# A change to a kernel

A Trainium2 kernel in Tile. Each change is traced through the code before it is run; then its result is given, and at the end why.

## The inputs

From the reference program:

~~~python
kernel_name = 'mk_adj_preln_d2_adj_512_87f22c'
def setup_inputs(seed: int = 0):
    np.random.seed(seed)
    _w = jnp.asarray
    def _rec_inputs():
        import jax
        import jax.numpy as jnp
        _gk = jax.random.key(seed)
        x = -0.0002928 + 1 * jax.random.normal(jax.random.fold_in(_gk, 1), (64, 256, 512), jnp.float32)
        _w = (1.0 + jnp.arange(256, dtype=jnp.float32)) ** -0.5
        _w = _w / _w.mean()
        _pij = jnp.clip(0.015625 * _w[:, None] * _w[None, :], 0.0, 1.0)
        _a = jax.random.uniform(jax.random.fold_in(_gk, 2), (64, 256, 256)) < _pij
        adj = _a
        return x, adj
    x, adj = _rec_inputs()
    def _L0_gnn_setup():
        import jax, jax.numpy as jnp
        import numpy as np
        QUERY_DIM = 512
        HEADS = 4
        DIM_HEAD = 64
        INNER = HEADS * DIM_HEAD
        B, N = (4, 2048)
        key = jax.random.key(seed)
        ks = jax.random.split(key, 6)
        s = 1.0 / np.sqrt(QUERY_DIM)
        x = jax.random.normal(ks[0], (B, N, QUERY_DIM), dtype=jnp.float32)
        adjacency_mask = jax.random.randint(ks[1], (B, N, N), 0, 2) > 0
        Wq = jax.random.normal(ks[2], (QUERY_DIM, INNER), dtype=jnp.float32) * s
        Wk = jax.random.normal(ks[3], (QUERY_DIM, INNER), dtype=jnp.float32) * s
        Wv = jax.random.normal(ks[4], (QUERY_DIM, INNER), dtype=jnp.float32) * s
        Wo = jax.random.normal(ks[5], (INNER, QUERY_DIM), dtype=jnp.float32) * (1.0 / np.sqrt(INNER))
        bo = jnp.zeros((QUERY_DIM,), dtype=jnp.float32)
        return {'x': x, 'adjacency_mask': adjacency_mask, 'Wq': Wq, 'Wk': Wk, 'Wv': Wv, 'Wo': Wo, 'bo': bo}
    _L0_gnn_all = _L0_gnn_setup()
    _L0_gnn_in = {k: v for k, v in _L0_gnn_all.items() if k in ('Wq', 'Wk', 'Wv', 'Wo', 'bo', )}
    del _L0_gnn_all
    def _L1_gnn_setup():
        import jax, jax.numpy as jnp
        import numpy as np
        EMB = 512
        HEADS = 8
        HEAD_DIM = 64
        INNER = HEADS * HEAD_DIM
        B, S = (2, 2048)
        SCALE = HEAD_DIM ** (-0.5)
        MIN_SCORE = -1000000000.0
        LN_EPS = 1e-05
        key = jax.random.key(seed)
        ks = jax.random.split(key, 6)
        x = jax.random.normal(ks[0], (B, S, EMB), dtype=jnp.float32)
        graph_mask = jax.random.uniform(ks[1], (B, S, S)) < 0.05
        gamma = jnp.ones((EMB,), jnp.float32)
        beta = jnp.zeros((EMB,), jnp.float32)
        w_qkv = jax.random.normal(ks[2], (3 * INNER, EMB), jnp.float32) * EMB ** (-0.5)
        w_out = jax.random.normal(ks[3], (EMB, INNER), jnp.float32) * INNER ** (-0.5)
        b_out = jnp.zeros((EMB,), jnp.float32)
        return {'x': x, 'graph_mask': graph_mask, 'gamma': gamma, 'beta': beta, 'w_qkv': w_qkv, 'w_out': w_out, 'b_out': b_out}
    _L1_gnn_all = _L1_gnn_setup()
    _L1_gnn_in = {k: v for k, v in _L1_gnn_all.items() if k in ('gamma', 'beta', 'w_qkv', 'w_out', 'b_out', )}
    del _L1_gnn_all
    return {
        "x": x,
        "adj": adj,
        "L0_gnn_Wq": _L0_gnn_in["Wq"],
        "L0_gnn_Wk": _L0_gnn_in["Wk"],
        "L0_gnn_Wv": _L0_gnn_in["Wv"],
        "L0_gnn_Wo": _L0_gnn_in["Wo"],
        "L0_gnn_bo": _L0_gnn_in["bo"],
        "L1_gnn_gamma": _L1_gnn_in["gamma"],
        "L1_gnn_beta": _L1_gnn_in["beta"],
        "L1_gnn_w_qkv": _L1_gnn_in["w_qkv"],
        "L1_gnn_w_out": _L1_gnn_in["w_out"],
        "L1_gnn_b_out": _L1_gnn_in["b_out"],
    }
~~~

## The kernel

This version passes the check below. Parts that the changes do not touch are left out, as marked.

~~~python
from contextlib import ExitStack
import concourse.bass as bass
import concourse.tile as tile
from concourse import mybir
from concourse.masks import make_identity
from concourse._compat import with_exitstack
FP = mybir.dt.float32
BF = mybir.dt.bfloat16
U8 = mybir.dt.uint8
I32 = mybir.dt.int32
AF = mybir.ActivationFunctionType
ALU = mybir.AluOpType
EPS = 1e-5
BIG = 1e30
SMAX = 3e38
LIMIT = 1e20
@with_exitstack
def general_path(
    ctx: ExitStack,
    tc: tile.TileContext,
    x: bass.AP,
    adj: bass.AP,
# ... lines 23 to 33 left out
):
    nc = tc.nc
    P = 128
    B, N, D = x.shape
    DH = 64
    G = 2
    NIC = N // P
    NT = G * NIC
    T = G * N
    NC = D // P
    I0 = wq.shape[1]
    I1 = w_out.shape[1]
    PR0, PR1 = I0 // P, I1 // P
    SCALE = DH ** -0.5
    const = ctx.enter_context(tc.tile_pool(name="gconst", bufs=1))
    io = ctx.enter_context(tc.tile_pool(name="gio", bufs=1))
    act = ctx.enter_context(tc.tile_pool(name="gact", bufs=1))
    sm = ctx.enter_context(tc.tile_pool(name="gsm", bufs=2))
    stat = ctx.enter_context(tc.tile_pool(name="gstat", bufs=2))
    ps_sc = ctx.enter_context(tc.tile_pool(name="gps_sc", bufs=3, space=bass.MemoryType.PSUM))
    ps_pt = ctx.enter_context(tc.tile_pool(name="gps_pt", bufs=2, space=bass.MemoryType.PSUM))
    ps_mm = ctx.enter_context(tc.tile_pool(name="gps_mm", bufs=3, space=bass.MemoryType.PSUM))
    ident = const.tile([P, P], FP, name="ident")
    make_identity(nc, ident)
    offdiag = const.tile([P, NIC, N], FP, name="offdiag")
# ... lines 59 to 63 left out
    mhalf = const.tile([P, NT], FP, name="mhalf")
    nc.gpsimd.memset(mhalf, -0.5)
    wqkv0 = const.tile([P, NC, 3, I0], FP, name="wqkv0")
    for k, w in enumerate((wq, wk, wv)):
        nc.scalar.dma_start(wqkv0[:, :, k, :], w.rearrange("(c p) o -> p c o", p=P))
    wo0 = const.tile([P, PR0, D], FP, name="wo0")
    nc.scalar.dma_start(wo0, wo.rearrange("(c p) o -> p c o", p=P))
    def row(v, name):
        t = const.tile([P, D], FP, name=name)
        nc.scalar.dma_start(t, bass.AP(tensor=v.tensor, offset=v.offset, ap=[[0, P], [1, D]]))
        return t
    bo_b = row(bo, "bo_b")
    bout_b = row(b_out, "bout_b")
    gb = const.tile([P, 2, NC], FP, name="gb")
    wqkv1 = const.tile([P, NC, 3 * I1], FP, name="wqkv1")
    wo1 = const.tile([P, PR1, D], FP, name="wo1")
    def late_weights():
        gbr = const.tile([2 * NC, P], FP, name="gbr")
        nc.scalar.dma_start(gbr[:NC], gamma.rearrange("(c p) -> c p", p=P))
        nc.scalar.dma_start(gbr[NC:], beta.rearrange("(c p) -> c p", p=P))
        pg = ps_mm.tile([P, 2, NC], FP, name="mm")
        nc.tensor.transpose(pg.rearrange("p a c -> p (a c)"), gbr, ident[:2 * NC, :2 * NC])
        nc.vector.tensor_copy(gb, pg)
        for src, dst in ((w_qkv, wqkv1), (w_out, wo1)):
            rows, nin = src.shape[0] // P, src.shape[1] // P
            for r0 in range(0, rows, 4):
                wr = act.tile([P, 4, src.shape[1]], FP, name="wr", tag=("h1", "oT1")[r0 // 4 % 2])
                nc.scalar.dma_start(wr, src[r0 * P:(r0 + 4) * P].rearrange("(r p) i -> p r i", p=P))
                for c in range(nin):
                    pw = ps_mm.tile([P, 4 * P], FP, name="mm")
# ... lines 94 to 98 left out
    def moments(src, name):
        mv = stat.tile([P, NT, 2], FP, name=name)
        for t in range(NT):
            bs = stat.tile([P, 6], FP, name="bs")
            nc.vector.bn_stats(bs, src[:, t, :])
            nc.vector.bn_aggr(mv[:, t, :], bs)
        return mv
    def rsqrt(var, name):
        r = stat.tile([P, NT], FP, name=name)
        nc.gpsimd.tensor_tensor(r, var, mhalf, ALU.pow)
        return r
    def center_scale(dst, src, mv, r):
        for t in range(NT):
            nc.vector.tensor_scalar(
                dst[:, t, :], src[:, t, :], mv[:, t, 0:1], r[:, t:t + 1],
                op0=ALU.subtract, op1=ALU.mult,
            )
    def transposed(h, name, evacuate):
        hT = act.tile([P, NC, T], FP, name=name)
        for c in range(NC):
            ph = ps_mm.tile([P, T], FP, name="mm")
            for t in range(NT):
                nc.tensor.transpose(ph[:, t * P:(t + 1) * P], h[:, t, c * P:(c + 1) * P], ident)
            evacuate(hT[:, c, :], ph, c)
        return hT
    def project(hT, w, inner, lyr):
        pairs = inner // P
        qT = act.tile([P, pairs, T], FP, name=f"qT{lyr}")
        kT = act.tile([P, pairs, T], FP, name=f"kT{lyr}")
        v = act.tile([P, NT, inner], FP, name=f"v{lyr}")
        for pr in range(pairs):
            for k, dst in ((0, qT), (1, kT)):
                pp = ps_mm.tile([P, T], FP, name="mm")
# ... lines 132 to 137 left out
        for t in range(NT):
            pv = ps_mm.tile([P, T], FP, name="mm")
# ... lines 140 to 146 left out
    def probs(qT, kT, neg, g, pr):
        sc = [ps_sc.tile([P, NIC, N], FP, name="sc") for _ in range(2)]
# ... lines 149 to 156 left out
        pm = sm.tile([P, 2, NIC, N], FP, name="pm")
        st = stat.tile([P, 3, 2, NIC], FP, name="st")
# ... lines 159 to 176 left out
    def weigh(pm, v, oT, g, pr):
        pT = sm.tile([P, 2, NIC, N], FP, name="pT")
        for e in range(2):
            pp = ps_pt.tile([P, NIC, N], FP, name="pt")
# ... lines 181 to 186 left out
        po = ps_mm.tile([P, T], FP, name="mm")
# ... lines 188 to 195 left out
    def attend(qkv, neg, pairs, lyr):
        qT, kT, v = qkv
        oT = act.tile([P, pairs, T], FP, name=f"oT{lyr}")
# ... lines 199 to 208 left out
    def combine(oT, w, pairs, res):
        for t in range(NT):
            po = ps_mm.tile([P, T], FP, name="mm")
            for pr in range(pairs):
                nc.tensor.matmul(
                    po[:, :D], oT[:, pr, t * P:(t + 1) * P], w[:, pr, :],
                    start=(pr == 0), stop=(pr == pairs - 1),
                )
            nc.vector.tensor_tensor(res[:, t, :], po[:, :D], res[:, t, :], ALU.add)
    def prepare(xt, ad):
        n0 = io.tile([P, NT, N], FP, name="n0")
        nc.gpsimd.tensor_scalar(n0, ad, -1.0, BIG, op0=ALU.add, op1=ALU.mult)
        n1 = io.tile([P, NT, N], FP, name="n1")
# ... lines 222 to 226 left out
        ve = stat.tile([P, NT], FP, name="ve0")
        nc.vector.tensor_scalar(ve, mv[:, :, 1], EPS, None, op0=ALU.add)
        h = act.tile([P, NT, D], FP, name="h0")
# ... lines 230 to 232 left out
        hT = transposed(
            h, "hT0", lambda d, p, c: nc.scalar.activation(d, p, AF.Relu)
        )
        qkv = project(hT, lambda c, k: wqkv0[:, c, k, :], I0, 0)
        return n0, n1, qkv
    def layer1_front(x1):
        mv = moments(x1, "mv1")
        ge = act.tile([P, NT, D], FP, name="h1")
# ... lines 241 to 245 left out
        ve = stat.tile([P, NT], FP, name="ve1")
# ... lines 247 to 252 left out
    def layer1_project(ge):
        hT = transposed(
            ge, "hT1",
            lambda d, p, c: nc.vector.tensor_scalar(
                d, p, gb[:, 0, c:c + 1], gb[:, 1, c:c + 1], op0=ALU.mult, op1=ALU.add
            ),
        )
        return project(hT, lambda c, k: wqkv1[:, c, k * I1:(k + 1) * I1], I1, 1)
    late_weights()
    with tc.For_i(0, B, G) as first:
        graphs = bass.ds(first, G)
        xt = io.tile([P, NT, D], FP, name="xt")
        nc.sync.dma_start(xt, x[graphs].rearrange("g (t p) d -> p (g t) d", p=P))
        ad = io.tile([P, NT, N], U8, name="ad")
        nc.sync.dma_start(ad, adj[graphs].rearrange("g (t p) j -> p (g t) j", p=P))
        n0, n1, qkv0 = prepare(xt, ad)
        oT0 = attend(qkv0, n0, PR0, 0)
        combine(oT0, wo0, PR0, xt)
        qkv1 = layer1_project(layer1_front(xt))
        oT1 = attend(qkv1, n1, PR1, 1)
# ... lines 273 to 293 left out
):
    nc = tc.nc
    P = 128
    B, N, D = x.shape
    DH = 64
    G = 2
    NSTEP = B // G
    NIC = N // P
    NT = G * NIC
    T = G * N
    NC = D // P
    I0 = wq.shape[1]
    I1 = w_out.shape[1]
    PR0, PR1 = I0 // P, I1 // P
    SCALE = DH ** -0.5
    const = ctx.enter_context(tc.tile_pool(name="const", bufs=1))
    io = ctx.enter_context(tc.tile_pool(name="io", bufs=2))
    act = ctx.enter_context(tc.tile_pool(name="act", bufs=1))
    sm = ctx.enter_context(tc.tile_pool(name="sm", bufs=2))
    stat = ctx.enter_context(tc.tile_pool(name="stat", bufs=4))
    dram = ctx.enter_context(tc.tile_pool(name="dram", bufs=2, space=bass.MemoryType.DRAM))
    ps_sc = ctx.enter_context(tc.tile_pool(name="ps_sc", bufs=4, space=bass.MemoryType.PSUM))
    ps_mm = ctx.enter_context(tc.tile_pool(name="ps_mm", bufs=1, space=bass.MemoryType.PSUM))
    ctx.enter_context(tc.manual_schedule(engines={mybir.EngineType.PE, mybir.EngineType.DVE, mybir.EngineType.Activation, mybir.EngineType.Pool}))
    banks, held = ["m0", "m1", "m2", "m3"], set()
    def mm_tile(shape, dt=FP, hold=False):
        tag = next(b for b in banks if b not in held)
        banks.remove(tag)
        banks.append(tag)
        if hold:
            held.add(tag)
        return ps_mm.tile(shape, dt, name="mm", tag=tag)
    identb = const.tile([P, P], BF, name="identb")
    nc.vector.tensor_copy(identb, ident)
    offdiag = const.tile([P, G, P], BF, name="offdiag")
    for g in range(G):
        nc.vector.tensor_scalar(offdiag[:, g, :], ident, -1.0, 1.0, op0=ALU.mult, op1=ALU.add)
    ones = const.tile([P, 32], FP, name="ones")
    nc.vector.memset(ones, 1.0)
    mhalf = const.tile([P, NT], FP, name="mhalf")
    nc.gpsimd.memset(mhalf, -0.5)
    NB = 7
    A_OF = {(0, 0): 0, (0, 1): 1, (1, 0): 2, (1, 1): 3}
    B_OF = ((0, 8, 7), (1, 3, 1))
    PRODUCT = {1: (0, 0), 2: (1, 1), 3: (6, 2), 4: (3, 6), 5: (2, 3), 6: (4, 4), 7: (5, 5)}
    def weight_sum(eng, w, i):
        n, a, b, op = (
            (5, 0, 2, ALU.subtract), (2, 2, 3, ALU.add), (4, 2, 0, ALU.subtract), (6, 1, 4, ALU.subtract),
        )[i]
        eng.tensor_tensor(w[:, n], w[:, a], w[:, b], op)
    def act_sums0(b, eng=nc.gpsimd):
        eng.tensor_tensor(b[:, 3], b[:, 7], b[:, 0], ALU.subtract)
    def act_sums1(b, eng=nc.gpsimd):
        eng.tensor_tensor(b[:, 4], b[:, 2], b[:, 3], ALU.subtract)
        eng.tensor_tensor(b[:, 5], b[:, 2], b[:, 7], ALU.subtract)
        eng.tensor_tensor(b[:, 6], b[:, 1], b[:, 4], ALU.subtract)
    H0, H1, HD = I0 // 2, I1 // 2, D // 2
    HC, HP1 = NC // 2, PR1 // 2
    wqk0 = const.tile([P, NB, HC, 2, H0], FP, name="wqk0")
    wv0 = const.tile([P, NC, I0], FP, name="wv0")
    wo0 = const.tile([P, PR0, D], FP, name="wo0")
    wqkv1 = const.tile([P, NB, HC, 3, H1], FP, name="wqkv1")
    wo1 = const.tile([P, NB, HP1, HD], FP, name="wo1")
    bo_b = const.tile([P, D], FP, name="bo_b")
    bout_b = const.tile([P, D], FP, name="bout_b")
    gb = const.tile([P, 2, NC], FP, name="gb")
    def first_weights():
        for i in range(2):
            for k, w in enumerate((wq, wk)):
                nc.sync.dma_start(
                    wqk0[:, 2 * i:2 * i + 2, :, k, :].rearrange("p j c o -> p (j c) o"),
                    w[:, i * H0:(i + 1) * H0].rearrange("(c p) o -> p c o", p=P),
                )
        nc.scalar.dma_start(wv0, wv.rearrange("(c p) o -> p c o", p=P))
        nc.scalar.dma_start(wo0, wo.rearrange("(c p) o -> p c o", p=P))
        for v, t in ((bo, bo_b), (b_out, bout_b)):
            nc.scalar.dma_start(t, bass.AP(tensor=v.tensor, offset=v.offset, ap=[[0, P], [1, D]]))
        gbr = sm.tile([2 * NC, P], FP, name="gbr", tag="inv", bufs=1)
        nc.scalar.dma_start(gbr[:NC], gamma.rearrange("(c p) -> c p", p=P))
        nc.scalar.dma_start(gbr[NC:], beta.rearrange("(c p) -> c p", p=P))
        return gbr
    def gamma_beta(gbr):
        pg = mm_tile([P, 2, NC])
        nc.tensor.transpose(pg.rearrange("p a c -> p (a c)"), gbr, ident[:2 * NC, :2 * NC])
        nc.vector.tensor_copy(gb, pg)
    def weight_loads():
        pair = act.tile([P, 2, 4, D], FP, name="wr", tag="oT1")
        blocks = [
            pair[:, 0], pair[:, 1],
            act.tile([P, 4, D], FP, name="wr", tag="v1"), io.tile([P, 4, D], FP, name="wr", tag="xt"),
        ]
        for n, wr in enumerate(blocks):
            src, r0 = (w_qkv, 4 * n) if n < 3 else (w_out, 0)
            nc.scalar.dma_start(wr, src[r0 * P:(r0 + 4) * P].rearrange("(r p) i -> p r i", p=P))
        return blocks
    def weight_block(wr, n, c):
        pw = mm_tile([P, 4 * P])
        for r in range(4):
            nc.tensor.transpose(pw[:, r * P:(r + 1) * P], wr[:, r, c * P:(c + 1) * P], ident)
        for i in range(2):
            blk = A_OF[i, c // HC]
            dst = wqkv1[:, blk, c % HC, n, :] if n < 3 else wo1[:, blk, c % HC, :]
            copy = nc.vector.tensor_copy if i == 0 and c % 2 == 0 else nc.scalar.copy
            copy(dst, pw[:, i * H1:(i + 1) * H1])
    S = [dict() for _ in range(NSTEP)]
    def load_h(s):
        h = act.tile([P, NT, D], FP, name="h")
        src = x[s * G:(s + 1) * G].rearrange("g (t p) d -> p (g t) d", p=P)
        if s == 0:
            for t in range(NT):
                nc.sync.dma_start(h[:, t, :], src[:, t, :])
        else:
            nc.sync.dma_start(h, src)
        ad = io.tile([P, NT, N], U8, name="ad", bufs=1)
        nc.sync.dma_start(ad, adj[s * G:(s + 1) * G].rearrange("g (t p) j -> p (g t) j", p=P))
        S[s].update(h=h, ad=ad)
    def load_x(s):
        xt = io.tile([P, NT, D], FP, name="xt")
        nc.sync.dma_start(xt, x[s * G:(s + 1) * G].rearrange("g (t p) d -> p (g t) d", p=P))
        S[s]["xt"] = xt
    def first_bias(s):
        xt = S[s]["xt"]
        for t in range(NT):
            nc.gpsimd.tensor_tensor(xt[:, t, :], xt[:, t, :], bo_b, ALU.add)
    def adjacency_cast(s):
        S[s]["adb"] = act.tile([P, NT, N], BF, name="adb", tag="ab")
        nc.gpsimd.tensor_copy(S[s]["adb"], S[s]["ad"])
    def neighbours(s, g):
        st = S[s]
        if g == 0:
            st["any"] = stat.tile([P, NT], FP, name="any_of", bufs=2)
        rows = slice(g * NIC, (g + 1) * NIC)
        nc.vector.tensor_reduce(
            st["any"][:, rows], st["ad"][:, rows], axis=mybir.AxisListType.X, op=ALU.max
        )
    def spread_neighbours(s):
        row = dram.tile([NT, P], FP, name="row")
        nc.sync.dma_start(row.rearrange("t p -> p t"), S[s]["any"])
        ne = S[s]["ne"] = act.tile([P, T], FP, name="ne")
        nc.sync.dma_start(ne, bass.AP(tensor=row.tensor, offset=row.offset, ap=[[0, P], [1, T]]))
    def adjacency_turn(s):
        adb = S[s]["adb"]
        pa = mm_tile([P, NIC, G, N], BF)
        for g in range(G):
            for kc in range(NIC):
                for ic in range(NIC):
                    nc.tensor.transpose(
                        pa[:, kc, g, ic * P:(ic + 1) * P],
                        adb[:, g * NIC + ic, kc * P:(kc + 1) * P], identb,
                    )
        S[s]["adT"] = act.tile([P, NIC, G, N], BF, name="adT", tag="ab")
        nc.scalar.copy(S[s]["adT"], pa)
    def masks(s):
        st = S[s]
        adT = st["adT"]
        n1 = st["n1"] = act.tile([P, NIC, G, N], BF, name="n1", bufs=3)
        n0 = st["n0"] = act.tile([P, NIC, G, N], BF, name="n0")
        nc.gpsimd.tensor_scalar(n1, adT, -1.0, BIG, op0=ALU.add, op1=ALU.mult)
        for kc in range(NIC):
            nc.gpsimd.tensor_tensor(
                n0[:, kc].rearrange("p g n -> p (g n)"),
                n1[:, kc].rearrange("p g n -> p (g n)"), st["ne"], ALU.mult,
            )
        for kc in range(NIC):
            v = n1[:, kc, :, kc * P:(kc + 1) * P]
            nc.gpsimd.tensor_tensor(v, v, offdiag, ALU.mult)
    def moments(mv, src, t):
        bs = stat.tile([P, 6], FP, name="bs")
        nc.vector.bn_stats(bs, src[:, t, :])
        nc.vector.bn_aggr(mv[:, t, 0:2], bs)
    def row_scales(s, var):
        st = S[s]
        st["r"] = stat.tile([P, NT], FP, name="r", bufs=3)
        st["mr"] = stat.tile([P, NT], FP, name="mr", bufs=3)
        nc.gpsimd.tensor_tensor(st["r"], var, mhalf, ALU.pow)
        nc.gpsimd.tensor_scalar(
            st["mr"], st["mean"][:, :, 0], -1.0, 0.0, op0=ALU.mult, op1=ALU.add
        )
        nc.gpsimd.tensor_tensor(st["mr"], st["mr"], st["r"], ALU.mult)
    def scale_row(s, t):
        h, r, mr = S[s]["h"], S[s]["r"][:, t:t + 1], S[s]["mr"][:, t:t + 1]
        if s == 0 and t % 2:
            nc.vector.tensor_scalar(h[:, t, :], h[:, t, :], r, mr, op0=ALU.mult, op1=ALU.add)
        else:
            nc.scalar.activation(h[:, t, :], h[:, t, :], AF.Identity, bias=mr, scale=r)
    def norm0(s, t):
        st = S[s]
        if t == 0:
            st["mean"] = stat.tile([P, NT, 2], FP, name="mv0", bufs=2)
        moments(st["mean"], st["h"], t)
        if t == NT - 1:
            ve = stat.tile([P, NT], FP, name="ve0", bufs=2)
            nc.gpsimd.tensor_scalar(
                ve, st["mean"][:, :, 1], EPS, 1.0, op0=ALU.add, op1=ALU.mult
            )
            row_scales(s, ve)
    def norm1(s, t):
        st, x1 = S[s], S[s]["xt"]
        if t == 0:
            st["mv"] = stat.tile([P, NT, 3], FP, name="mv1", bufs=2)
            st["mean"] = stat.tile([P, NT, 2], FP, name="mg", bufs=2)
            st["h"] = act.tile([P, NT, D], FP, name="h")
        mv, h = st["mv"], st["h"]
        moments(mv, x1, t)
        nc.scalar.mul(mv[:, t, 2:3], mv[:, t, 0:1], -1.0)
        nc.scalar.activation(h[:, t, :], x1[:, t, :], AF.Relu, bias=mv[:, t, 2:3])
    def second_bias(s, t):
        x1 = S[s]["xt"]
        nc.gpsimd.tensor_tensor(x1[:, t, :], x1[:, t, :], bout_b, ALU.add)
    def norm1_rest(s, t):
        st = S[s]
        mv, mg, h = st["mv"], st["mean"], st["h"]
        moments(mg, h, t)
        if t == NT - 1:
            ve = stat.tile([P, NT], FP, name="ve1", bufs=2)
            nc.gpsimd.tensor_scalar(ve, mv[:, :, 1], EPS, EPS, op0=ALU.add, op1=ALU.mult)
            nc.gpsimd.tensor_tensor(ve, ve, mg[:, :, 1], ALU.add)
            row_scales(s, ve)
    def transpose_h(s, lyr, c):
        st = S[s]
        if c == 0:
            st["hT"] = act.tile([P, NB + 1, HC, N], FP, name="hT")
        ph = mm_tile([P, G, N])
        pv = ph.rearrange("p g n -> p (g n)")
        for t in range(NT):
            nc.tensor.transpose(pv[:, t * P:(t + 1) * P], st["h"][:, t, c * P:(c + 1) * P], ident)
        b0, b1, step = B_OF[c // HC]
        dst = st["hT"][:, b0:b1:step, c % HC, :]
        if lyr == 0:
            nc.scalar.activation(dst, ph, AF.Relu)
        else:
            nc.scalar.activation(
                dst, ph, AF.Identity, bias=gb[:, 1, c:c + 1], scale=gb[:, 0, c:c + 1]
            )
    def evacuate(n, bank, region):
        r11, r12, r21, r22 = region
        add = nc.vector.tensor_tensor
        if n == 1:
            nc.scalar.copy(r21, bank)
        elif n == 6:
            add(r21, bank, r21, ALU.add)
        elif n == 5:
            add(r22, bank, r21, ALU.add)
        elif n == 7:
            add(r22, bank, r22, ALU.add)
        elif n == 2:
            nc.scalar.copy(r11, bank)
        elif n == 3:
            add(r12, bank, r21, ALU.add)
        else:
            add(r21, bank, r21, ALU.add)
    def accumulate(n, bank, region, u, last):
        r11, r12, r21, r22 = region
        add = nc.vector.tensor_tensor
        if n == 1:
            nc.scalar.copy(u, bank)
        elif n == 6:
            add(u, bank, u, ALU.add)
        elif n in (5, 7):
            add(r22, bank, r22, ALU.add)
        elif n == 2:
            add(r11, bank, r11, ALU.add)
        elif n == 4:
            add(r21, bank, r21, ALU.add)
        else:
            add(r12, bank, r12, ALU.add)
        sums = SUM_U_LAST if last else SUM_U
        if n in sums:
            r = region[sums[n]]
            (nc.vector if last else nc.gpsimd).tensor_tensor(r, r, u, ALU.add)
    SUM_U = {7: 3, 3: 1, 4: 2}
    SUM_U_LAST = {6: 1, 7: 3, 4: 2}
    SHARED = {2: 1, 4: 7, 3: 5}
    def bank_of(st, key, n, width):
        if n not in SHARED:
            hold = n in SHARED.values()
            bank = mm_tile([P, 2, width], hold=hold)
            if hold:
                st[key, n] = bank, banks[-1]
            return bank, True
        bank, tag = st.pop((key, SHARED[n]))
        held.remove(tag)
        banks.remove(tag)
        banks.append(tag)
        return bank, False
    def project_qk(s, lyr, a, n):
        st = S[s]
        half, w = (PR0, PR1)[lyr] // 2, (wqk0, wqkv1)[lyr]
        if n == 1:
            for pr in (a, a + half):
                st["qk", lyr, pr] = sm.tile([P, 2, T], FP, name="qk", bufs=3)
        t0, t1 = st["qk", lyr, a], st["qk", lyr, a + half]
        bank, first = bank_of(st, ("qk", a), n, N)
        wa, ba = PRODUCT[n]
        for k in range(2):
            for c in range(HC):
                nc.tensor.matmul(
                    bank[:, k, :], w[:, wa, c, k, a * P:(a + 1) * P], st["hT"][:, ba, c, :],
                    start=first and (k, c) == (0, 0), stop=(k, c) == (1, HC - 1),
                    skip_group_check=True,
                )
        def rest():
            evacuate(n, bank, (t0[:, :, :N], t0[:, :, N:], t1[:, :, :N], t1[:, :, N:]))
            if lyr == 0 and n in (3, 4):
                t = t0 if n == 3 else t1
                nc.gpsimd.tensor_tensor(t[:, 0, :], t[:, 0, :], st["ne"], ALU.mult)
        return rest
    def token_rows(out_tile, width):
        return [
            out_tile[:, j * NIC:(j + 1) * NIC, i * width:(i + 1) * width]
            for i in range(2) for j in range(2)
        ]
    def project_v0(s, t):
        st = S[s]
        if t == 0:
            st["v0"] = act.tile([P, NT, I0], FP, name="v0")
        bank = mm_tile([P, I0])
        for c in range(NC):
# ... lines 612 to 616 left out
            )
        return lambda: nc.scalar.copy(st["v0"][:, t, :], bank)
    def project_v1(s, n):
        st = S[s]
        if n == 1:
            st["v1"] = act.tile([P, NT, I1], FP, name="v1")
        bank, first = bank_of(st, "v", n, H1)
        wa, ba = PRODUCT[n]
        for t in range(NIC):
            for c in range(HC):
                nc.tensor.matmul(
                    bank[:, t, :], st["hT"][:, ba, c, t * P:(t + 1) * P], wqkv1[:, wa, c, 2, :],
                    start=first and (t, c) == (0, 0), stop=(t, c) == (NIC - 1, HC - 1),
                    skip_group_check=True,
                )
        return lambda: evacuate(n, bank, token_rows(st["v1"], H1))
    def combine0(s, t):
        st = S[s]
        bank = mm_tile([P, D])
        for pr in range(PR0):
            nc.tensor.matmul(
                bank, st["oT0"][:, pr, t // NIC, t % NIC * P:(t % NIC + 1) * P], wo0[:, pr, :],
                start=(pr == 0), stop=(pr == PR0 - 1),
            )
        return lambda: nc.vector.tensor_tensor(st["xt"][:, t, :], bank, st["xt"][:, t, :], ALU.add)
    def combine1(s, n):
        st = S[s]
        if n == 1:
            st["u"] = sm.tile([P, NIC, HD], FP, name="u", bufs=1)
        bank, first = bank_of(st, "c", n, HD)
        wa, ba = PRODUCT[n]
        for t in range(NIC):
            for c in range(HP1):
                nc.tensor.matmul(
                    bank[:, t, :], st["oT1"][:, ba, c, t * P:(t + 1) * P], wo1[:, wa, c, :],
                    start=first and (t, c) == (0, 0), stop=(t, c) == (NIC - 1, HP1 - 1),
                    skip_group_check=True,
                )
        return lambda: accumulate(n, bank, token_rows(st["xt"], HD), st["u"], s == NSTEP - 1)
    def store_block(s, i, j):
        rows, cols = slice(j * NIC, (j + 1) * NIC), slice(i * HD, (i + 1) * HD)
        nc.sync.dma_start(
            out[s * G + j, :, cols].rearrange("(t p) d -> p t d", p=P), S[s]["xt"][:, rows, cols]
        )
    def store(s):
        nc.sync.dma_start(
            out[s * G:(s + 1) * G].rearrange("g (t p) d -> p (g t) d", p=P), S[s]["xt"]
        )
    units = [0]
    def scores(s, lyr, pr):
        st = S[s]
        qk = st.pop(("qk", lyr, pr))
        sc = [[ps_sc.tile([P, NIC, N], FP, name="sc") for e in range(2)] for g in range(G)]
        for g in range(G):
# ... lines 671 to 678 left out
        p = [sm.tile([P, G, NIC, N], FP, name="p", bufs=4) for _ in range(2)]
        pd = sm.tile([P, 2, G, N], FP, name="pd", bufs=1)
        st["sc", lyr, pr], st["p", lyr, pr] = sc, (p, pd)
    def mask_scores(s, lyr, pr, g):
        st = S[s]
        sc, (p, pd), neg = st["sc", lyr, pr][g], st["p", lyr, pr], st[f"n{lyr}"]
        for e in range(2):
            nc.vector.tensor_tensor(p[e][:, g], sc[e], neg[:, :, g, :], ALU.add)
    def exponentials(s, lyr, pr, g):
        p, pd = S[s]["p", lyr, pr]
        for e in range(2):
            nc.scalar.activation(p[e][:, g], p[e][:, g], AF.Exp, scale=SCALE)
    def engine_of(s, lyr, pr):
        return nc.vector if (s, lyr) == (NSTEP - 1, 1) and pr in (1, 3) else nc.gpsimd
    def key_halves(s, lyr, pr, e):
        p, pd = S[s]["p", lyr, pr]
        engine_of(s, lyr, pr).tensor_tensor(pd[:, e], p[e][:, :, 0, :], p[e][:, :, 1, :], ALU.add)
    def weigh(s, lyr, pr, first):
        st = S[s]
        p, pd = st.pop(("p", lyr, pr))
        po = ps_sc.tile([P, G, N], FP, name="sc")
        for g in range(G):
            for kc in range(NIC):
                for r0 in range(0, P, 32):
                    nc.tensor.matmul(
                        po[r0:r0 + 32, g, :],
                        st[f"v{lyr}"][:, g * NIC + kc, pr * P + r0:pr * P + r0 + 32],
                        p[r0 // DH][:, g, kc, :], start=(kc == 0), stop=(kc == NIC - 1),
                    )
        if lyr == 0:
            if first:
                st["oT0"] = act.tile([P, PR0, G, N], FP, name="oT0")
            dst = st["oT0"][:, pr]
        else:
            if first:
                st["oT1"] = act.tile([P, NB + 1, HP1, N], FP, name="oT1")
            b0, b1, step = B_OF[pr // HP1]
            dst = st["oT1"][:, b0:b1:step, pr % HP1, :]
        nc.scalar.copy(dst, po)
        sums = mm_tile([P, N])
        for g in range(G):
            for e in range(2):
                r0 = 32 * (2 * g + e)
                nc.tensor.matmul(
                    sums[r0:r0 + 32, :], ones, pd[:, e, g, :], start=True, stop=True
                )
        st["dst", lyr, pr] = dst, sums
    def invert(s, lyr, pr):
        st = S[s]
        dst, sums = st["dst", lyr, pr]
        inv = sm.tile([P, N], FP, name="inv", bufs=1)
        for i in range(2):
# ... lines 731 to 736 left out
        invb = sm.tile([P, G, N], FP, name="invb", bufs=1)
        for g in range(G):
            for e in range(2):
                r0 = 32 * (2 * g + e)
                for d0 in range(e * DH, (e + 1) * DH, 32):
                    queue = nc.scalar if d0 % DH and (s, lyr, pr) == (NSTEP - 1, 1, 3) else nc.sync
                    queue.dma_start(invb[d0:d0 + 32, g, :], inv[r0:r0 + 32, :])
        st["dst", lyr, pr] = dst, invb
    def normalise(s, lyr, pr):
        dst, invb = S[s].pop(("dst", lyr, pr))
        engine_of(s, lyr, pr).tensor_tensor(dst, dst, invb, ALU.mult)
    PERIOD = 6.13
    LAST = 0.001
    events = []
    def at(period, place, fn, *args):
        events.append((period * PERIOD + place, len(events), fn, args))
    def at_dense(period, place, length, fn, *args):
        rest = []
        at(period, place, lambda: rest.append(fn(*args)))
        at(period, place + length - LAST, lambda: rest[0]())
    def at_set(period, place, order, fn, *args):
        for i, n in enumerate(order):
            at_dense(period, place + i / 7, 1 / 7, fn, *args, n)
    SET = (1, 6, 5, 2, 7, 3, 4)
    SETC = (1, 5, 2, 6, 7, 3, 4)
    def visit(period, w, prev, cur):
        w -= 0.0003
        if 0 <= prev[0] < NSTEP:
            at(period, w, weigh, *prev)
            last = prev[:2] == (NSTEP - 1, 1)
            at(period, w + (0.05 if last and prev[2] in (1, 3) else 0), invert, *prev[:3])
            at(period, w + (0.63 if prev[1:3] == (1, 1) else 0.55), normalise, *prev[:3])
        if 0 <= cur[0] < NSTEP:
            at(period, w, scores, *cur)
            at(period, w, mask_scores, *cur, 0)
            at(period, w + 0.05, exponentials, *cur, 0)
            at(period, w + 1 / 7, mask_scores, *cur, 1)
            at(period, w + 0.18, exponentials, *cur, 1)
            at(period, w + 0.2, key_halves, *cur, 0)
            at(period, w + 0.3, key_halves, *cur, 1)
    AT_C0, AT_Q0, AT_V0, AT_H1, AT_C1 = 3.0, 3.57, 4.57, 5.13, 5.131
    for s in range(-1, NSTEP):
        p = s
        if s >= 0:
            visit(p, 0.0, (s + 1, 0, 0, True), (s + 1, 0, 1))
            visit(p, 1.0, (s + 1, 0, 1, False), (s, 1, 0))
        visit(p, 2.0, (s, 1, 0, True), (s, 1, 2))
        visit(p, 3.0, (s, 1, 2, False), (s, 1, 1))
        visit(p, AT_Q0 + 2 / 7, (s, 1, 1, False), (s, 1, 3))
        if s >= 0:
            visit(p, AT_V0, (s, 1, 3, False), (s + 2, 0, 0))
    visit(-2, AT_V0, (-1, 0, 0, True), (0, 0, 0))
    visit(-2, AT_H1, (0, 0, 0, True), (0, 0, 1))
    visit(-2, AT_H1 + 0.67, (0, 0, 1, False), (-1, 0, 0))
    visit(-1, 2.3, (-1, 0, 0, False), (1, 0, 0))
    for s in range(NSTEP):
        p = s - 2
        if s == 1:
            p -= 3.93 / PERIOD
        at(p - 1 if s != 1 else -2, 5.7 if s != 1 else 3.2, load_h, s)
        at(p, (2.9, 2.4)[s] if s < 2 else 0.2, adjacency_cast, s)
        for t in range(NT):
            at(p, 0.5 + 0.4 * t if s != 1 else 1.8 + 0.2 * t, norm0, s, t)
            at(p, 2.3 + 0.1 * t if s != 1 else 2.6 + 0.1 * t, scale_row, s, t)
        for g in range(G):
            at(p, (1.8, 2.7)[s] if s < 2 else 0.58 + 0.14 * g, neighbours, s, g)
        at(p, (1.81, 2.71)[s] if s < 2 else 0.75, spread_neighbours, s)
        at(p, (3.146, 3.584)[s] if s < 2 else 2.2, adjacency_turn, s)
        at(p, (3.3, 3.727)[s] if s < 2 else 2.75, masks, s)
        for c in range(NC):
            at(p, AT_C0 + 0.14 * (c // 2) + 0.001 * c, transpose_h, s, 0, c)
        at(p, AT_C0 + 0.1, lambda s=s: act_sums0(S[s]["hT"]))
        at(p, AT_C0 + 0.2, lambda s=s: act_sums1(S[s]["hT"]))
        at_set(p, AT_Q0 if s != 1 else 3.3, SET, project_qk, s, 0, 0)
        for t in range(NT):
            at_dense(p, AT_V0 + 0.14 * t, 0.14, project_v0, s, t)
        p = s - 1
        if s == 0:
            p -= 2.23 / PERIOD
        at(p, 1.0 if s else 0.0, load_x, s)
        at(p, 1.8 if s else 0.8, first_bias, s)
        for t in range(NT):
            at_dense(p, AT_C0 + 0.01 + 0.14 * t, 0.14, combine0, s, t)
            at(p, AT_C0 + 0.3 + 0.14 * t, norm1, s, t)
            at(p, (3.55, 3.7, 4.05, 4.2)[t], norm1_rest, s, t)
            at(p, 3.62 + 0.08 * t, second_bias, s, t)
            at(p, 4.5 + 0.1 * t, scale_row, s, t)
        for c in range(NC):
            at(p, AT_H1 + 0.0001 * c, transpose_h, s, 1, c)
        at(p, AT_C1 + 0.15, lambda s=s: act_sums0(S[s]["hT"]))
        at(p, AT_C1 + 0.5, lambda s=s: act_sums1(S[s]["hT"]))
        p = s
        at_set(p, 0.0, SET, project_qk, s, 1, 0)
        at_set(p, 1.0, SET, project_v1, s)
        at_set(p, 2.0, SET, project_qk, s, 1, 1)
        at(p, 4.55, lambda s=s: act_sums0(S[s]["oT1"], engine_of(s, 1, 1)))
        if s < NSTEP - 1:
            at(p, AT_C1 + 0.1, lambda s=s: act_sums1(S[s]["oT1"]))
            at_set(p, AT_C1, SETC, combine1, s)
            at(p, 6.3, store, s)
        else:
            at(p, AT_C1 + 0.4, lambda s=s: act_sums1(S[s]["oT1"], nc.vector))
            at_set(p, AT_C1, (1, 5, 2, 3, 6, 7, 4), combine1, s)
            for n, (i, j) in enumerate(((0, 0), (0, 1), (1, 1), (1, 0))):
                at(p, AT_C1 + (3, 6, 6, 7)[n] / 7, store_block, s, i, j)
    gbr, blocks = [], []
    at(-3, 5.71, lambda: gbr.append(first_weights()))
    for i in range(4):
        at(-2, 2.75, weight_sum, nc.vector, wqk0, i)
    at(-2, 3.5, lambda: blocks.extend(weight_loads()))
    at(-2, AT_V0 + 0.2, lambda: gamma_beta(gbr[0]))
    for i in range(16):
        place = 3.3 - 3.93 + 1 / 7 - 0.0005 if i < 4 else 0.2 + 0.07 * i if i < 8 else 1.34 + 0.1 * (i - 8)
        at(-1, place, lambda i=i: weight_block(blocks[i // 4], i // 4, i % 4))
    for i in range(4):
        at(-1, 0.1 + 0.01 * i, weight_sum, nc.vector, wqkv1[:, :, :, 0, :], i)
        at(-1, 1.0 + 0.01 * i, weight_sum, nc.vector, wqkv1[:, :, :, 1, :], i)
        at(0, 0.2 + i / 7, weight_sum, nc.vector, wqkv1[:, :, :, 2, :], i)
        at(0, 1.3 + 0.5 * i, weight_sum, nc.gpsimd, wo1, i)
    for _, _, fn, args in sorted(events, key=lambda e: e[:2]):
        fn(*args)
def kernel_body(tc, *args):
    nc = tc.nc
    B, N, _ = args[0].shape
    P = 128
    with tc.tile_pool(name="guard", bufs=1) as guard:
        extremes = guard.tile([P, B // 2 * 6], FP, name="extremes")
        ident = guard.tile([P, P], FP, name="ident")
        make_identity(nc, ident)
        fast_path(tc, *args, ident, extremes)
        safe = guard.tile([1, 1], I32, name="safe")
        with tc.tile_pool(name="gps", bufs=1, space=bass.MemoryType.PSUM) as ps:
            top = guard.tile([P, 1], FP, name="top")
            nc.vector.tensor_reduce(top, extremes, axis=mybir.AxisListType.X, op=ALU.max)
            row = ps.tile([1, P], FP, name="row")
            nc.tensor.transpose(row, top, ident)
            all_top = guard.tile([1, 1], FP, name="all_top")
# ... lines 874 to 878 left out
_INS = ['x', 'adj', 'L0_gnn_Wq', 'L0_gnn_Wk', 'L0_gnn_Wv', 'L0_gnn_Wo', 'L0_gnn_bo',
        'L1_gnn_gamma', 'L1_gnn_beta', 'L1_gnn_w_qkv', 'L1_gnn_w_out', 'L1_gnn_b_out']
_OUTS = [((64, 256, 512), 'float32')]
def kernel(**inputs):
# ... lines 883 to 889 left out
    for name in _INS:
        a = _np.ascontiguousarray(inputs[name])
        arrays[f"in_{name}_dram"] = a
        args.append(nc.dram_tensor(f"in_{name}_dram", a.shape, _mybir.dt.from_np(a.dtype), kind="ExternalInput").ap())
    for i, (shape, dtype) in enumerate(_OUTS):
        dt = _mybir.dt.from_np(_np.dtype(dtype))
        args.append(nc.dram_tensor(f"out_{i}_dram", shape, dt, kind="ExternalOutput").ap())
# ... lines 897 to 902 left out
~~~

## The check

Each version is built for the chip and then run in the instruction-level simulator with its race detector on. The run must end, and the outputs must be finite and agree with the reference within bounds. A version can fail by a data race, a semaphore race, a deadlock, NaN or inf, wrong values, a read of memory that it has not written, or a refusal by the build. The simulator fills memory that was never written with NaN and refuses most reads of bytes that still belong to an earlier tile. Tile gives a tile its slot at its first write; tiles of one tag take their slots in the order in which the code first writes them, while other ready work may be reordered; a deadlock over slots is found when the kernel is built.

## Change 1, to the kernel above

~~~diff
--- before.py
+++ after.py
@@ -335,6 +335,7 @@
     NB = 7
     A_OF = {(0, 0): 0, (0, 1): 1, (1, 0): 2, (1, 1): 3}
     B_OF = ((0, 8, 7), (1, 3, 1))
+    O_OF = ((0, 6, 5), (1, 3, 1))
     PRODUCT = {1: (0, 0), 2: (1, 1), 3: (6, 2), 4: (3, 6), 5: (2, 3), 6: (4, 4), 7: (5, 5)}
     def weight_sum(eng, w, i):
         n, a, b, op = (
@@ -342,16 +343,16 @@
         )[i]
         eng.tensor_tensor(w[:, n], w[:, a], w[:, b], op)
     def act_sums0(b, eng=nc.gpsimd):
-        eng.tensor_tensor(b[:, 3], b[:, 7], b[:, 0], ALU.subtract)
+        eng.tensor_tensor(b[:, 3], b[:, 7 if b.shape[1] > NB else 5], b[:, 0], ALU.subtract)
     def act_sums1(b, eng=nc.gpsimd):
         eng.tensor_tensor(b[:, 4], b[:, 2], b[:, 3], ALU.subtract)
-        eng.tensor_tensor(b[:, 5], b[:, 2], b[:, 7], ALU.subtract)
+        eng.tensor_tensor(b[:, 5], b[:, 2], b[:, 7 if b.shape[1] > NB else 5], ALU.subtract)
         eng.tensor_tensor(b[:, 6], b[:, 1], b[:, 4], ALU.subtract)
     H0, H1, HD = I0 // 2, I1 // 2, D // 2
-    HC, HP1 = NC // 2, PR1 // 2
+    HC, HP0, HP1 = NC // 2, PR0 // 2, PR1 // 2
     wqk0 = const.tile([P, NB, HC, 2, H0], FP, name="wqk0")
     wv0 = const.tile([P, NC, I0], FP, name="wv0")
-    wo0 = const.tile([P, PR0, D], FP, name="wo0")
+    wo0 = const.tile([P, NB, HP0, HD], FP, name="wo0")
     wqkv1 = const.tile([P, NB, HC, 3, H1], FP, name="wqkv1")
     wo1 = const.tile([P, NB, HP1, HD], FP, name="wo1")
     bo_b = const.tile([P, D], FP, name="bo_b")
@@ -365,7 +366,11 @@
                     w[:, i * H0:(i + 1) * H0].rearrange("(c p) o -> p c o", p=P),
                 )
         nc.scalar.dma_start(wv0, wv.rearrange("(c p) o -> p c o", p=P))
-        nc.scalar.dma_start(wo0, wo.rearrange("(c p) o -> p c o", p=P))
+        for i in range(2):
+            nc.scalar.dma_start(
+                wo0[:, 2 * i:2 * i + 2].rearrange("p j c o -> p (j c) o"),
+                wo[:, i * HD:(i + 1) * HD].rearrange("(c p) o -> p c o", p=P),
+            )
         for v, t in ((bo, bo_b), (b_out, bout_b)):
             nc.scalar.dma_start(t, bass.AP(tensor=v.tensor, offset=v.offset, ap=[[0, P], [1, D]]))
         gbr = sm.tile([2 * NC, P], FP, name="gbr", tag="inv", bufs=1)
@@ -421,15 +426,15 @@
     def neighbours(s, g):
         st = S[s]
         if g == 0:
-            st["any"] = stat.tile([P, NT], FP, name="any_of", bufs=2)
+            st["any"] = stat.tile([P, NT], BF, name="any_of", bufs=2)
         rows = slice(g * NIC, (g + 1) * NIC)
         nc.vector.tensor_reduce(
             st["any"][:, rows], st["ad"][:, rows], axis=mybir.AxisListType.X, op=ALU.max
         )
     def spread_neighbours(s):
-        row = dram.tile([NT, P], FP, name="row")
+        row = dram.tile([NT, P], BF, name="row")
         nc.sync.dma_start(row.rearrange("t p -> p t"), S[s]["any"])
-        ne = S[s]["ne"] = act.tile([P, T], FP, name="ne")
+        ne = S[s]["ne"] = act.tile([P, T], BF, name="ne")
         nc.sync.dma_start(ne, bass.AP(tensor=row.tensor, offset=row.offset, ap=[[0, P], [1, T]]))
     def adjacency_turn(s):
         adb = S[s]["adb"]
@@ -458,13 +463,13 @@
             v = n1[:, kc, :, kc * P:(kc + 1) * P]
             nc.gpsimd.tensor_tensor(v, v, offdiag, ALU.mult)
     def moments(mv, src, t):
-        bs = stat.tile([P, 6], FP, name="bs")
+        bs = stat.tile([P, 6], FP, name="bs", bufs=2)
         nc.vector.bn_stats(bs, src[:, t, :])
         nc.vector.bn_aggr(mv[:, t, 0:2], bs)
     def row_scales(s, var):
         st = S[s]
-        st["r"] = stat.tile([P, NT], FP, name="r", bufs=3)
-        st["mr"] = stat.tile([P, NT], FP, name="mr", bufs=3)
+        st["r"] = stat.tile([P, NT], FP, name="r", bufs=2)
+        st["mr"] = stat.tile([P, NT], FP, name="mr", bufs=2)
         nc.gpsimd.tensor_tensor(st["r"], var, mhalf, ALU.pow)
         nc.gpsimd.tensor_scalar(
             st["mr"], st["mean"][:, :, 0], -1.0, 0.0, op0=ALU.mult, op1=ALU.add
@@ -482,14 +487,15 @@
             st["mean"] = stat.tile([P, NT, 2], FP, name="mv0", bufs=2)
         moments(st["mean"], st["h"], t)
         if t == NT - 1:
-            ve = stat.tile([P, NT], FP, name="ve0", bufs=2)
+            ve = stat.tile([P, NT], FP, name="ve", bufs=2)
             nc.gpsimd.tensor_scalar(
                 ve, st["mean"][:, :, 1], EPS, 1.0, op0=ALU.add, op1=ALU.mult
             )
             row_scales(s, ve)
-    def norm1(s, t):
-        st, x1 = S[s], S[s]["xt"]
-        if t == 0:
+    NORM1 = (2, 3, 0, 1)
+    def norm1(s, k):
+        st, x1, t = S[s], S[s]["xt"], NORM1[k]
+        if k == 0:
             st["mv"] = stat.tile([P, NT, 3], FP, name="mv1", bufs=2)
             st["mean"] = stat.tile([P, NT, 2], FP, name="mg", bufs=2)
             st["h"] = act.tile([P, NT, D], FP, name="h")
@@ -500,12 +506,12 @@
     def second_bias(s, t):
         x1 = S[s]["xt"]
         nc.gpsimd.tensor_tensor(x1[:, t, :], x1[:, t, :], bout_b, ALU.add)
-    def norm1_rest(s, t):
-        st = S[s]
+    def norm1_rest(s, k):
+        st, t = S[s], NORM1[k]
         mv, mg, h = st["mv"], st["mean"], st["h"]
         moments(mg, h, t)
-        if t == NT - 1:
-            ve = stat.tile([P, NT], FP, name="ve1", bufs=2)
+        if k == NT - 1:
+            ve = stat.tile([P, NT], FP, name="ve", bufs=2)
             nc.gpsimd.tensor_scalar(ve, mv[:, :, 1], EPS, EPS, op0=ALU.add, op1=ALU.mult)
             nc.gpsimd.tensor_tensor(ve, ve, mg[:, :, 1], ALU.add)
             row_scales(s, ve)
@@ -581,7 +587,7 @@
         half, w = (PR0, PR1)[lyr] // 2, (wqk0, wqkv1)[lyr]
         if n == 1:
             for pr in (a, a + half):
-                st["qk", lyr, pr] = sm.tile([P, 2, T], FP, name="qk", bufs=3)
+                st["qk", lyr, pr] = sm.tile([P, 2, T], FP, name="qk", bufs=2)
         t0, t1 = st["qk", lyr, a], st["qk", lyr, a + half]
         bank, first = bank_of(st, ("qk", a), n, N)
         wa, ba = PRODUCT[n]
@@ -630,29 +636,22 @@
                     skip_group_check=True,
                 )
         return lambda: evacuate(n, bank, token_rows(st["v1"], H1))
-    def combine0(s, t):
-        st = S[s]
-        bank = mm_tile([P, D])
-        for pr in range(PR0):
-            nc.tensor.matmul(
-                bank, st["oT0"][:, pr, t // NIC, t % NIC * P:(t % NIC + 1) * P], wo0[:, pr, :],
-                start=(pr == 0), stop=(pr == PR0 - 1),
-            )
-        return lambda: nc.vector.tensor_tensor(st["xt"][:, t, :], bank, st["xt"][:, t, :], ALU.add)
-    def combine1(s, n):
+    def combine(s, lyr, n):
         st = S[s]
         if n == 1:
             st["u"] = sm.tile([P, NIC, HD], FP, name="u", bufs=1)
+        oT, w, half = st[f"oT{lyr}"], (wo0, wo1)[lyr], (HP0, HP1)[lyr]
         bank, first = bank_of(st, "c", n, HD)
         wa, ba = PRODUCT[n]
         for t in range(NIC):
-            for c in range(HP1):
+            for c in range(half):
                 nc.tensor.matmul(
-                    bank[:, t, :], st["oT1"][:, ba, c, t * P:(t + 1) * P], wo1[:, wa, c, :],
-                    start=first and (t, c) == (0, 0), stop=(t, c) == (NIC - 1, HP1 - 1),
+                    bank[:, t, :], oT[:, ba, c, t * P:(t + 1) * P], w[:, wa, c, :],
+                    start=first and (t, c) == (0, 0), stop=(t, c) == (NIC - 1, half - 1),
                     skip_group_check=True,
                 )
-        return lambda: accumulate(n, bank, token_rows(st["xt"], HD), st["u"], s == NSTEP - 1)
+        last = (s, lyr) == (NSTEP - 1, 1)
+        return lambda: accumulate(n, bank, token_rows(st["xt"], HD), st["u"], last)
     def store_block(s, i, j):
         rows, cols = slice(j * NIC, (j + 1) * NIC), slice(i * HD, (i + 1) * HD)
         nc.sync.dma_start(
@@ -707,13 +706,12 @@
                     )
         if lyr == 0:
             if first:
-                st["oT0"] = act.tile([P, PR0, G, N], FP, name="oT0")
-            dst = st["oT0"][:, pr]
-        else:
-            if first:
-                st["oT1"] = act.tile([P, NB + 1, HP1, N], FP, name="oT1")
-            b0, b1, step = B_OF[pr // HP1]
-            dst = st["oT1"][:, b0:b1:step, pr % HP1, :]
+                st["oT0"] = act.tile([P, NB, HP0, N], FP, name="oT0")
+        elif first:
+            st["oT1"] = act.tile([P, NB, HP1, N], FP, name="oT1")
+        half = (HP0, HP1)[lyr]
+        b0, b1, step = O_OF[pr // half]
+        dst = st[f"oT{lyr}"][:, b0:b1:step, pr % half, :]
         nc.scalar.copy(dst, po)
         sums = mm_tile([P, N])
         for g in range(G):
@@ -745,7 +743,7 @@
     def normalise(s, lyr, pr):
         dst, invb = S[s].pop(("dst", lyr, pr))
         engine_of(s, lyr, pr).tensor_tensor(dst, dst, invb, ALU.mult)
-    PERIOD = 6.13
+    PERIOD = 6.2
     LAST = 0.001
     events = []
     def at(period, place, fn, *args):
@@ -759,6 +757,7 @@
             at_dense(period, place + i / 7, 1 / 7, fn, *args, n)
     SET = (1, 6, 5, 2, 7, 3, 4)
     SETC = (1, 5, 2, 6, 7, 3, 4)
+    SETC0 = (1, 6, 5, 2, 7, 3, 4)
     def visit(period, w, prev, cur):
         w -= 0.0003
         if 0 <= prev[0] < NSTEP:
@@ -774,7 +773,7 @@
             at(period, w + 0.18, exponentials, *cur, 1)
             at(period, w + 0.2, key_halves, *cur, 0)
             at(period, w + 0.3, key_halves, *cur, 1)
-    AT_C0, AT_Q0, AT_V0, AT_H1, AT_C1 = 3.0, 3.57, 4.57, 5.13, 5.131
+    AT_C0, AT_Q0, AT_V0, AT_H1, AT_C1 = 3.0, 3.64, 4.64, 5.2, 5.201
     for s in range(-1, NSTEP):
         p = s
         if s >= 0:
@@ -782,7 +781,7 @@
             visit(p, 1.0, (s + 1, 0, 1, False), (s, 1, 0))
         visit(p, 2.0, (s, 1, 0, True), (s, 1, 2))
         visit(p, 3.0, (s, 1, 2, False), (s, 1, 1))
-        visit(p, AT_Q0 + 2 / 7, (s, 1, 1, False), (s, 1, 3))
+        visit(p, AT_Q0, (s, 1, 1, False), (s, 1, 3))
         if s >= 0:
             visit(p, AT_V0, (s, 1, 3, False), (s + 2, 0, 0))
     visit(-2, AT_V0, (-1, 0, 0, True), (0, 0, 0))
@@ -804,9 +803,9 @@
         at(p, (3.146, 3.584)[s] if s < 2 else 2.2, adjacency_turn, s)
         at(p, (3.3, 3.727)[s] if s < 2 else 2.75, masks, s)
         for c in range(NC):
-            at(p, AT_C0 + 0.14 * (c // 2) + 0.001 * c, transpose_h, s, 0, c)
+            at(p, AT_C0 + 0.001 * c, transpose_h, s, 0, c)
         at(p, AT_C0 + 0.1, lambda s=s: act_sums0(S[s]["hT"]))
-        at(p, AT_C0 + 0.2, lambda s=s: act_sums1(S[s]["hT"]))
+        at(p, AT_C0 + (0.2 if s < 2 else 0.35), lambda s=s: act_sums1(S[s]["hT"]))
         at_set(p, AT_Q0 if s != 1 else 3.3, SET, project_qk, s, 0, 0)
         for t in range(NT):
             at_dense(p, AT_V0 + 0.14 * t, 0.14, project_v0, s, t)
@@ -815,12 +814,16 @@
             p -= 2.23 / PERIOD
         at(p, 1.0 if s else 0.0, load_x, s)
         at(p, 1.8 if s else 0.8, first_bias, s)
-        for t in range(NT):
-            at_dense(p, AT_C0 + 0.01 + 0.14 * t, 0.14, combine0, s, t)
-            at(p, AT_C0 + 0.3 + 0.14 * t, norm1, s, t)
-            at(p, (3.55, 3.7, 4.05, 4.2)[t], norm1_rest, s, t)
-            at(p, 3.62 + 0.08 * t, second_bias, s, t)
-            at(p, 4.5 + 0.1 * t, scale_row, s, t)
+        place = 1.75 if s else 2.48
+        at(p, place, lambda s=s: act_sums0(S[s]["oT0"]))
+        at(p, place + 0.01, lambda s=s: act_sums1(S[s]["oT0"]))
+        for i, n in enumerate(SETC0):
+            at_dense(p, AT_C0 + 0.14 + i / 14, 1 / 14, combine, s, 0, n)
+        for t in range(NT):
+            at(p, (3.8, 3.82, 3.94, 3.96)[t], norm1, s, t)
+            at(p, (4.08, 4.1, 4.22, 4.24)[t], norm1_rest, s, t)
+            at(p, 4.0 + 0.08 * t, second_bias, s, t)
+            at(p, 4.6 + 0.1 * t, scale_row, s, t)
         for c in range(NC):
             at(p, AT_H1 + 0.0001 * c, transpose_h, s, 1, c)
         at(p, AT_C1 + 0.15, lambda s=s: act_sums0(S[s]["hT"]))
@@ -832,17 +835,18 @@
         at(p, 4.55, lambda s=s: act_sums0(S[s]["oT1"], engine_of(s, 1, 1)))
         if s < NSTEP - 1:
             at(p, AT_C1 + 0.1, lambda s=s: act_sums1(S[s]["oT1"]))
-            at_set(p, AT_C1, SETC, combine1, s)
+            at_set(p, AT_C1, SETC, combine, s, 1)
             at(p, 6.3, store, s)
         else:
             at(p, AT_C1 + 0.4, lambda s=s: act_sums1(S[s]["oT1"], nc.vector))
-            at_set(p, AT_C1, (1, 5, 2, 3, 6, 7, 4), combine1, s)
+            at_set(p, AT_C1, (1, 5, 2, 3, 6, 7, 4), combine, s, 1)
             for n, (i, j) in enumerate(((0, 0), (0, 1), (1, 1), (1, 0))):
                 at(p, AT_C1 + (3, 6, 6, 7)[n] / 7, store_block, s, i, j)
     gbr, blocks = [], []
     at(-3, 5.71, lambda: gbr.append(first_weights()))
     for i in range(4):
         at(-2, 2.75, weight_sum, nc.vector, wqk0, i)
+        at(-2, AT_V0, weight_sum, nc.vector, wo0, i)
     at(-2, 3.5, lambda: blocks.extend(weight_loads()))
     at(-2, AT_V0 + 0.2, lambda: gamma_beta(gbr[0]))
     for i in range(16):
~~~

### Trace

**1. Hunks in order.**
- `O_OF` is added. `act_sums0/1` read block 5 instead of 7 when `b.shape[1]` is 7.
- `wo0` becomes `[P, NB, HP0, HD]` and is loaded by two DMAs.
- `any_of`, `row` and `ne` become BF.
- `bs` goes from 4 to 2 slots, `r` and `mr` from 3 to 2. `ve0` and `ve1` merge into `ve`.
- `norm1` and `norm1_rest` take rows in the order 2, 3, 0, 1.
- `qk` goes from 3 to 2 slots.
- `combine0` and `combine1` become `combine`, so layer 0 also uses seven products, `u` and held banks.
- `oT0` becomes `[P, 7, 1, 256]` and `oT1` has 7 blocks.
- `PERIOD` is 6.2, the late places move by 0.07, the visit of (s,1,3) moves to `AT_Q0`, and layer 0's transposes and sums and layer 1's norms move.
- `weight_sum` on `wo0` is added.

**2. Block 5 in place.** Does `b[:, 5] = b[:, 2] - b[:, 5]` lose a value still needed? `O_OF[0] = (0, 6, 5)` selects blocks 0 and 5, `O_OF[1]` selects 1 and 2. So block 5 holds K half 0 of graph 1, which was block 7. `act_sums0` makes b3 = b5 - b0 first. In `act_sums1`, b4 uses b2 and b3, then b5 is overwritten, and b6 uses b1 and b4. In `PRODUCT` only n=7 reads block 5, and it wants the new value. `hT` keeps 8 blocks and takes the 7 branch. Normalisation of old block 5 must come earlier: layer 1 pr 1 is at 3.64+0.63=4.27, sums0 at 4.55; pr 3 at 5.19, sums1 at 5.301 (5.601 on the last step). The values stand.

**3. Layer 0 timing of these sums.** `normalise(s,0,1)` is at 1.55 and `act_sums0` at 1.75. For s=0 the absolute places are -7.2+0.67+0.55=-5.98 and -6.2-2.23+2.48=-5.95. Both follow.

**4. `wo0` layout.** `wo0[:, 2 * i:2 * i + 2]` puts row chunk j of column half i into block 2i+j, which is `A_OF`. Sums run at -7.76 on Vector, after the DMA events at period -3; first use is at -5.29. Each block is written before it is read.

**5. Result of `combine` in layer 0.** Order 1,6,5,2,7,3,4: u=P1; u+=P6; r22+=P5; r11+=P1+P2 through the shared bank; r22+=P7 then +u; r12+=P5+P3 then +u; r21+=P7+P4 then +u. These are the four sums that layer 1's order yields. The shared matmuls have `start=False` over columns already written, and each held bank is begun by its own first matmul's start. The Trainium skill's PSUM page says such a matmul adds where the bit is set, so the evacuation gets P1+P2. `last` is true only for (31,1), so `SUM_U` applies here and u is complete before n=7.

**6. `qk` with two slots.** Is a pair still unread when the next is evacuated? Per period: (s,1,0),(s,1,2) are written from 0.142, read at 1.0 and 2.0; (s,1,1),(s,1,3) are written from 2.142, read at 3.0 and 3.6397; layer 0's pair is first written at 3.782, read at 4.64 and 6.2-0.0003; the next first write is at 6.342. Start: pair 0 is read at -7.76 and -7.2; pair 1 is first written at -6.83+0.142=-6.69, read at -3.9 and 0. Moving the visit to `AT_Q0` makes this fit; at the old +2/7 it would have stuck.

**7. Held banks.** Can four be busy? Steady layer 0 `combine` spans 3.14 to 3.639, between the 2.9997 and 3.6397 visits, with no other `mm_tile` inside. It holds at most two banks. Layer 0's four transposes at 3.000 to 3.003 each issue their copy at once, and the previous set ended at 2.999. Start is the tight case: `project_v0(1)` tiles at -5.49, -5.35, -5.21, -5.07 overlap `combine(0,0)` from -5.29.
With banks a,b,c,d from t=1: t1→a, n1→b held, n6→c, t1 evacuated, t2→d, n6 evacuated, n5→a held, n2 releases b, t2 evacuated, t3→c, n7→d held, n3 releases a, n4 releases d. No bank is reassigned before its evacuation has been issued. Weight block 8 at -4.86 then takes b. `adjacency_turn(1)` and weight blocks 0 to 3 keep the same offset from `project_qk(1)`, since both carry 3.93. The layer 1 `combine` ends at 6.200, alongside the next `project_qk`, with at most d still finishing.

**8. Other single slots.** `hT`: layer 0's ends at 5.06, layer 1's starts at 5.2; at start `hT(0)` ends its reads at -7.34 and `hT(1)` begins at -7.13. `oT0` is read until 3.6 and rewritten at 6.2. `u` spans 3.14–3.64 and 5.2–6.2. `h`: transposes at 3.0, `norm1` at 3.8, transposes at 5.2, load at 5.7. `inv`/`invb`: normalise (s,1,2) at 3.55, invert (s,1,1) at 3.64; normalise at 4.27, next at 4.64. `r`/`mr` live 1.7–2.6 and 4.24–4.9. Each slot's readers precede its next writer.

**9. Norm order.** k=0 creates the tiles with t=2; k=3 is last, so `ve` reads all four rows after they exist. `norm1` ends at 3.96 and `second_bias` starts at 4.0.

**10. BF neighbours.** Values are 0 or 1, exact in bf16. `masks` and `rest` mix BF and FP operands on GPSIMD in SBUF. The 2-byte strided DMA has matching dtypes, so it needs no cast on a sync queue. Can a check for low-precision reduction refuse `tensor_reduce` into BF? The op is max, which accumulates no rounding; the Trainium skill does not say what a builder checks. This stays a residual doubt.

**11. Space, bytes per partition.** const: 928 small + 14336 + 4096 + 7168 + 43008 + 14336 + 4096 + 32 = 88000. io: 16384 + 1024 = 17408. act: oT1 tag 16384 (set by `pair`), v1 8192, h 8192, ab 2048, ne 1024, n1 6144, n0 2048, hT 16384, v0 4096, oT0 7168 = 71680. sm: 1024 + 8192 + 2048 + 16384 + 4096 + 2048 = 33792. Guard: 768 + 512 + three small at 32 = 1376. stat at 32-byte padding: 14 × 32 + 2 × 64 = 576. Sum 212832, against the Trainium skill's SBUF figure of about 208 KiB = 212992. That leaves almost nothing; the six dropped stat slots (192 bytes) are what bring it under. Guard tiles in left-out `kernel_body` lines could still add a little to the sum.

**12. Left out.** Parts of `scores`, `invert`, `project_v0` and `kernel_body` are unseen; none of the printed changes depends on a name they would have to change.

**13. Weighing.** No printed line gives a wrong value, an unwritten read or a cycle. The riskiest access is the two-slot `qk`, closed by `visit(p, AT_Q0, (s, 1, 1, False), (s, 1, 3))`. What remains is a build refusal over space or the BF reduction. The forecast is a pass.

Verdict before the run: it passes the check (chance of passing: 80 in 100).

### Result

The version passed the check.

## Why change 1 passed

A near version deadlocked:

~~~text
DeadlockException: Deadlock detected!
Tile ad_2444 (needed by I-2445, InstDMACopy from kernel.py::413) is waiting for a slot of tag 'ad' (without tag= or offset=, a tile's tag is its name) of pool 'io' (bufs=1); all of that tag's slots are held by ad_1629.
Tile oT0_1669 (needed by I-1670, InstTensorCopy from kernel.py::715) is waiting for a slot of tag 'oT0' (without tag= or offset=, a tile's tag is its name) of pool 'act' (bufs=1); all of that tag's slots are held by oT0_853.
[cut]
~~~

From that version to this one:

~~~diff
--- before.py
+++ after.py
@@ -774,7 +774,4 @@
             at(period, w + 0.2, key_halves, *cur, 0)
             at(period, w + 0.3, key_halves, *cur, 1)
-            if cur[1:] == (0, 1):
-                at(period + 1, 1.75, lambda: act_sums0(S[cur[0]]["oT0"]))
-                at(period + 1, 1.76, lambda: act_sums1(S[cur[0]]["oT0"]))
     AT_C0, AT_Q0, AT_V0, AT_H1, AT_C1 = 3.0, 3.64, 4.64, 5.2, 5.201
     for s in range(-1, NSTEP):
@@ -818,4 +815,7 @@
         at(p, 1.0 if s else 0.0, load_x, s)
         at(p, 1.8 if s else 0.8, first_bias, s)
+        place = 1.75 if s else 2.48
+        at(p, place, lambda s=s: act_sums0(S[s]["oT0"]))
+        at(p, place + 0.01, lambda s=s: act_sums1(S[s]["oT0"]))
         for i, n in enumerate(SETC0):
             at_dense(p, AT_C0 + 0.14 + i / 14, 1 / 14, combine, s, 0, n)
~~~

The most fragile new access is `act_sums0` and `act_sums1` on the single-slot `oT0`. `act_sums0` must come after pair 0's `normalise`, `act_sums1` after layer 0's last, and both before the `combine` products that read them and before the next step's `oT0` is first written.

For a middle step, in places of the period that holds its `combine`, `normalise` of pair 1 is at 1.55, the sums at 1.75 and 1.76, and `combine` from 3.14. The next `oT0` is written at about 6.2. `place = 1.75 if s else 2.48` under `p = s - 1` puts them there. For step 0 the places are -5.98, -5.95 and -5.29.

The near version used `at(period + 1, 1.75, ...)` inside `visit`. The visit with `cur` (s+1, 0, 1) is already in period s, where that step's `combine` runs, so the sums came at 7.95 in that scale. That is after `combine` and after the next `oT0` copy at 6.2.

The Activation copy then waits for a slot whose old tile still has Pool sums listed later, and `manual_schedule` covers both engines. The message reports the wait: `oT0_1669` waits for tag 'oT0', held by `oT0_853`. Those are likely steps 2 and 1. The `ad` wait likely follows from the stall.

The deciding rule comes from the code and the message: with bufs=1 and the order fixed by `manual_schedule`, the old tile's last accessor must not be listed behind work that waits for the next tile's first write.

On a chip. No chip run of this version is shown, and a pass in the simulator leaves that open.

The trace in hindsight. Step 3 decided it, by placing the sums after `normalise`, with step 8 showing `oT0` rewritten only at 6.2. No step on which the forecast rests is false, but a remark in step 6 and one in step 10 are. Recounting gives 212832 bytes against about 208 KiB, and the `qk` and bank places hold. The pass settles step 10's doubt about the bf16 max reduction and step 11's about space, as far as the build and simulator go. Step 12 set unseen lines aside without guessing. Step 6's remark that the old visit place would have stuck does not follow from the code. The layer 0 write at 3.782 goes to `t1` and can take the slot of (s,1,1), read at 3.0. `t0` is first written at about 4.21, after a read of (s,1,3) at 3.925, so two `qk` slots would also do there, and step 13's credit to that visit goes with the remark. What the old +2/7 would break is an order: `normalise` of (s,1,1) would fall at about 4.555, after `act_sums0` at 4.55; that version is not run. Step 10 is wrong that `masks` mixes BF and FP: with `ne` in BF all its tensors are BF, and only `rest` mixes.

To carry over. When work on a single-slot tile is moved in a hand-placed schedule, compute its absolute place for the first and a middle step, and check that it falls after its producers, before its readers, and before the next tile of that tag is written.
